# A change to a kernel

A Trainium2 kernel in raw Bass. Each change is traced through the code before it is run; then its result is given, and at the end why.

## The inputs

The reference program's inputs, by name, type and shape:

~~~text
x: float32 [3125, 128]
src: int32 [53125]
dst: int32 [53125]
edge_attr_4: float32 [53125, 4]
edge_type_64: int32 [53125]
L0_gnn_W_w: float32 [128, 128]
L0_gnn_W_b: float32 [128]
L0_gnn_a_w: float32 [4, 64]
L0_gnn_a_b: float32 [4]
L1_gnn_W: float32 [128, 128]
L2_gnn_agg_W: float32 [128, 128]
L2_gnn_agg_b: float32 [128]
L2_gnn_edge_W1: float32 [4, 128]
L2_gnn_edge_b1: float32 [128]
L2_gnn_edge_W2: float32 [128, 1]
L2_gnn_edge_b2: float32 [1]
L2_gnn_upd_W1: float32 [256, 128]
L2_gnn_upd_b1: float32 [128]
L2_gnn_upd_W2: float32 [128, 128]
L2_gnn_upd_b2: float32 [128]
L2_gnn_ln_g: float32 [128]
L2_gnn_ln_b: float32 [128]
L2_gnn_res_W: float32 [128, 128]
L3_gnn_W_self: float32 [128, 128]
L3_gnn_b_self: float32 [128]
L3_gnn_W_msg: float32 [128, 128]
L3_gnn_b_msg: float32 [128]
L3_gnn_rel_emb: float32 [64, 128]
~~~

## The kernel

This version passes the check below. Parts that the changes do not touch are left out, as marked.

~~~python
import concourse.bass as bass
from concourse import mybir
from contextlib import ExitStack
fp32 = mybir.dt.float32
bf16 = mybir.dt.bfloat16
fp32r = mybir.dt.float32r
i32 = mybir.dt.int32
ALU = mybir.AluOpType
ACT = mybir.ActivationFunctionType
AX = mybir.AxisListType.X
P = 128
F = 128
H = 4
FH = F // H
U = 4
ROW0 = F + H
KW = F + 2 * H
KB = 3
# ... lines 19 to 26 stand in the diff
NREL = 64
BIG = 1.0e30
PAD_DST = 1000000
SAFE_RANGE = 60.0
LN_EPS = 1e-5
SLOPE = 0.2
PAYS = 6
RBUF = 2
OBUF = 3
ABUF = 6
XBUF = 4
ACH = 5
CBUF = 6
RG = 3
RANK0 = 4096.0
def gnn_kernel(nc, ins, out):
    N = ins["x"].shape[0]
    E = ins["src"].shape[0]
    NB = -(-N // P)
    LASTR = N - (NB - 1) * P
    NN = NB * P
    GE = U * P
    NCH = -(-E // (16 * P)) * 16
    NG = NCH // U
    FULLP = E // GE
    REM = E - FULLP * GE
    CW = min(20, NCH)
    JN = NB + 1
    NT = NB * JN
    HT = JN // 2
    HW = HT * P
    NU = 2 * NB
    NBATCH = -(-NT // BT)
    BANKS = -(-NB // 4)
# ... lines 61 to 72 left out
    assert JN % 2 == 0 and NT % BT <= 3 and BANKS <= 7 and NG <= P and NCH <= 416 and NB <= 25 and CW % 2 == 0 and SETS >= 4
# ... lines 74 to 79 left out
    ACT2 = range(NB - (NB - HNB) // 2, NB)
    assert QNB and QNB <= ACT1[-1] and HNB < ACT2[0]
    def blocks(i):
        return range(4 * i, min(4 * i + 4, NB))
    def nodes(i):
        return slice(blocks(i)[0], blocks(i)[-1] + 1)
    def piece_of(i):
        return 0 if i < QBANK else 1 if i < HBANK else 2
    def cols(i):
        return slice(blocks(i)[0] * P, (blocks(i)[-1] + 1) * P)
    def width(i):
        return len(blocks(i)) * P
    def even(q):
        n, more = divmod(NB, BANKS)
        b = n * q + min(q, more)
        return range(b, b + n + (q < more))
    def even_cols(q):
        return slice(even(q)[0] * P, (even(q)[-1] + 1) * P)
    def even_width(q):
        return len(even(q)) * P
    def even_spot(b):
        q = [q for q in range(BANKS) if b in even(q)][0]
        return 4 * q + b - even(q)[0]
    def even_need(i):
        return 1 + [q for q in range(BANKS) if blocks(i)[-1] in even(q)][0]
# ... lines 105 to 119 stand in the diff
        return range(RG * g, min(RG * g + RG, NB))
    def kgroup(i):
        return range(KB * i, min(KB * i + KB, NB))
    tab = [nc.dram_tensor("tab0", (NN, ROW0), fp32, kind="Internal").ap()]
    tab += [nc.dram_tensor(f"tab{n}", (NN, F), fp32, kind="Internal").ap() for n in (1, 2, 3)]
    ndt = nc.dram_tensor("ndt", (NN, 2 * H), fp32, kind="Internal").ap()
    rows_d = nc.dram_tensor("rows_d", (2, NT * P), bf16, kind="Internal").ap()
    adj_d = nc.dram_tensor("adj_d", (BANKS, P, NB, 4 * P), bf16, kind="Internal").ap()
    crel_d = nc.dram_tensor("crel_d", (BANKS, NREL, 4 * P), fp32, kind="Internal").ap()
    rc_d = nc.dram_tensor("rc_d", (1, NN), fp32, kind="Internal").ap()
    ctx = ExitStack()
    with ctx:
        def sb(name, shape, dt=fp32):
            return ctx.enter_context(nc.sbuf_tensor(name, shape, dt))
        def sem(name):
            return ctx.enter_context(nc.semaphore(name))
        with ExitStack() as early:
            def shape_only(name, width):
                return early.enter_context(nc.sbuf_tensor(name, [P, width], fp32r))
            xh_r = shape_only("xh_r", 3200)
            identr_r = shape_only("identr_r", P)
            shape_only("kp_pad", 4950 - 3200 - P)
            shape_only("ring_pad", 6272)
            adjf_r = shape_only("adjf_r", 512 * XBUF)
            xl3_r = shape_only("xl3_r", 3200)
# ... lines 145 to 150 left out
        XT = sb("XT", [P, NN])
# ... lines 152 to 154 left out
        T1f = big[:, T1_0:T1_0 + NN]
        T1 = T1f.rearrange("p (b f) -> p b f", f=F)
        rcB = big[:, RC_0:RC_0 + NN]
        AG = big[:, AG_0:AG_0 + NN]
        SUMS = big[:, AG_0:AG_0 + NB * VW].rearrange("p (b k) -> p b k", k=VW)
        SPLIT = big[:, AG_0:AG_0 + NB * ROW0]
        NX = big[:, NX_0:NX_0 + NN].rearrange("p (b f) -> p b f", f=F)
# ... lines 162 to 173 left out
        XH = xh_r[:, 0:NN].rearrange("p (b f) -> p b f", f=F)
        XL = xl_r[:, 0:NN].rearrange("p (b f) -> p b f", f=F)
        XL3 = xl3_r[:, 0:NN].rearrange("p (b f) -> p b f", f=F)
# ... lines 177 to 198 left out
        far_row = ring[:, RBUF * HW:RBUF * HW + 2 * NT].bitcast(i32)
        far_sum = ring[:, RBUF * HW + 2 * NT:RBUF * HW + 4 * NT].bitcast(fp32)
# ... lines 201 to 203 left out
        adjf = adjf_r[:, :].rearrange("p (r n) -> p r n", r=XBUF)
        identr = identr_r[:, :]
        crel = ring[:, 9472:9472 + 4 * 4 * P].bitcast(fp32).rearrange("p (r n) -> p r n", r=2)
        crelT = ring[:, 11520:11520 + 4 * CT].bitcast(fp32).rearrange("p (r n) -> p r n", r=2)
        adj3 = ring[:, 0:3 * ACH * 4 * P].rearrange("p (r k n) -> p r k n", r=3, k=ACH)
        crel3 = ring[:, 7680:7680 + 4 * 4 * P].bitcast(fp32).rearrange("p (r n) -> p r n", r=2)
        vo = sb("vo", [P, 3 * BT * (VW + P)])
        vals = vo[:, 0:3 * BT * VW].rearrange("p (r t k) -> p r t k", r=3, t=BT)
        ohd = vo[:, 3 * BT * VW:3 * BT * (VW + P)].rearrange("p (r t k) -> p r t k", r=3, t=BT)
        adj3v = vo[:, 0:3 * ACH * 2 * P].bitcast(bf16).rearrange("p (r k n) -> p r k n", r=3, k=ACH)
        PAY = vo[:, 0:PAYS * JN * CW].bitcast(bf16).rearrange("p (r c k j) -> p r c k j", r=2, k=PAYS, j=JN)
        g_row = vo[:, 0:ROW0]
        g_vals = vo[:, 140:140 + VW]
        g_oh = vo[:, 280:280 + P]
        g_ohm = vo[:, 410:410 + P]
        g_dg = vo[:, 540:540 + H * P].rearrange("p (h e) -> p h e", h=H)
        g_nd = vo[:, 1060:1060 + 2 * H]
        g_rel = vo[:, 1070:1070 + F]
        g_m = vo[:, 1200:1200 + H]
        g_z = vo[:, 1210:1210 + H]
        g_lz = vo[:, 1220:1220 + H]
        g_w = vo[:, 1230:1230 + H]
        g_idx = vo[:, 1242:1243].bitcast(i32)
        g_dix = vo[:, 1244:1245].bitcast(i32)
# ... lines 228 to 233 stand in the diff
        SLr = sb("SLr", [P, 2, NT], bf16)
        SLd = vo[:, 1700:1700 + JN * BP].bitcast(bf16).rearrange("p (j b t) -> p j b t", j=JN, t=2)
        EWS = sb("EWS", [P, NT])
        SD = sb("SD", [P, 2, NCH])
        SI = vo[:, 0:2 * NCH].bitcast(i32).rearrange("p (k c) -> p k c", k=2)
        SS = vo[:, 2 * NCH:4 * NCH].bitcast(i32).rearrange("p (k c) -> p k c", k=2)
        TY = sb("TY", [P, NCH])
        EW = sb("EW", [P, NCH])
        rowsb = sb("rowsb", [4 * JN, 2, 2, P], bf16)
        crow = sb("crow", [NB, P])
        SDP = sb("SDP", [P, NB, 3, H], bf16)
        sdr = sb("sdr", [P, NB, H])
        iota_i = sb("iota_i", [P, P], i32)
        pcol_i = sb("pcol_i", [P, 1], i32)
        iota = sb("iota", [P, P])
        iotam = sb("iotam", [P, P])
        iotab = sb("iotab", [P, P], bf16)
        pcol = sb("pcol", [P, 1])
        pcolm = sb("pcolm", [P, 1])
        ident = sb("ident", [P, P])
        identb = sb("identb", [P, P], bf16)
        nidentb = sb("nidentb", [P, P], bf16)
        TRI = sb("TRI", [P, P], bf16)
        onesb = sb("onesb", [P, P], bf16)
# ... lines 258 to 302 left out
        S = sb("S", [4, U, P])
# ... lines 304 to 331 left out
        z = sb("z", [P, 2, BT, H])
        lz = sb("lz", [P, 2, BT, H])
# ... lines 334 to 343 left out
        PS = ctx.enter_context(nc.psum_tensor("PS", [P, 4096], fp32))
        def bank(i):
            return PS[:, 512 * i:512 * (i + 1)]
# ... lines 347 to 414 left out
        scattered = sem("scattered")
# ... lines 416 to 418 left out
        vals_ready = sem("vals_ready")
# ... lines 420 to 439 left out
        rel_mm = sem("rel_mm")
        adj_cp = sem("adj_cp")
        adjf_cp = sem("adjf_cp")
        identr_ready = sem("identr_ready")
        adj_io = [sem(f"adj_io{n}") for n in range(ABUF)]
        applied = sem("applied")
        acc = sem("acc")
        crel_cp = sem("crel_cp")
        crel_tr = sem("crel_tr")
        crelT_cp = sem("crelT_cp")
        crel_io = [sem(f"crel_io{n}") for n in range(2)]
        ag_ready = sem("ag_ready")
        post = sem("post")
        mm2 = sem("mm2")
        mm2_add = sem("mm2_add")
        silu2 = sem("silu2")
        xr = sem("xr")
        xr_add = sem("xr_add")
        upx = sem("upx")
        upx_cp = sem("upx_cp")
        up1 = sem("up1")
        up1_sum = sem("up1_sum")
        up1_act = sem("up1_act")
        up2 = sem("up2")
        g_done = sem("g_done")
# ... lines 465 to 471 stand in the diff
        out_done = sem("out_done")
        g_tab = sem("g_tab")
        passed = sem("passed")
        g_max = sem("g_max")
        g_max_i = sem("g_max_i")
        g_max_got = sem("g_max_got")
        g_max_mm = sem("g_max_mm")
        g_nodes = sem("g_nodes")
        g_self = sem("g_self")
        g_step = [sem(f"g_step{n}") for n in range(2)]
        g_idxs = [sem(f"g_idxs{n}") for n in range(2)]
        g_got = [sem(f"g_got{n}") for n in range(2)]
        g_exp = sem("g_exp")
        g_mm = [sem(f"g_mm{n}") for n in range(2)]
        g_own = sem("g_own")
        block = ctx.enter_context(nc.Block())
        W0_LOADS = 4
        W_LOADS = 16
        def row(v):
            return v.rearrange("(o f) -> o f", o=1).to_broadcast([P, v.shape[0]])
        def col(v):
            return v.rearrange("(f o) -> f o", o=1)
        def norm_wait(eng, n, piece=2):
            eng.wait_ge(norm_act, 3 * n - 2 + piece)
            if piece:
# ... lines 497 to 504 left out
        def gen_past(L):
            return sum(gen_total(n) for n in range(1, L))
        def batch_end(k):
            return min(BT * (k + 1), NT)
# ... lines 509 to 514 left out
        def widened(eng, s):
            acts = sum(1 for n in range(s + 1) if on_act(n))
# ... lines 517 to 531 left out
        def _(sp):
# ... lines 533 to 566 left out
            def row_load(k, h, sem_, to=rows):
                sp.dma_start(to[:, k, h % RBUF, :], rows_d[k:k + 1, h * HW:(h + 1) * HW].to_broadcast([P, HW])).then_inc(sem_[h % RBUF], 16)
# ... lines 569 to 591 left out
            with sp.If(general == 1):
                sp.dma_start(tab[0].rearrange("(b p) f -> p b f", p=P), T0[:, :, :]).then_inc(g_tab, 16)
# ... lines 594 to 596 left out
            sp.dma_start(rc_d.rearrange("o (b p) -> (o b) p", p=P), crow[:, :]).then_inc(rc_out, 16)
            sp.wait_ge(rc_out, 16)
            sp.dma_start(rcB, rc_d.to_broadcast([P, NN])).then_inc(rc_out, 16)
            for q in range(BANKS):
                w = even_width(q)
                for b in range(NB):
                    s = q * NB + b
                    sp.wait_ge(adj_cp, s + 1)
                    sp.dma_start(adj_d[q][:, b, 0:w], adj[:, s % ABUF, 0:w]).then_inc(adj_io[s % ABUF], 16)
                sp.wait_ge(crel_cp, q + 1)
                sp.dma_start(crel_d[q][:, 0:w], crel[0:NREL, q % 2, 0:w]).then_inc(crel_io[q % 2], 16)
            with sp.If(general == 1):
                norm_wait(sp, 1)
                sp.dma_start(tab[1].rearrange("(b p) f -> p b f", p=P), X[:, :, :]).then_inc(g_tab, 16)
            for r in range(ABUF):
                sp.wait_ge(adj_io[r], adj_stored(r))
            for r in range(2):
                sp.wait_ge(crel_io[r], crel_stored(r))
            sp.wait_ge(applied, BANKS * NB)
            for h in range(NU):
                if h >= RBUF:
                    sp.wait_ge(hots_src, 2 * NU + h - RBUF + 1)
                row_load(0, h, row_in[0])
                if h == RBUF - 1:
                    for i in range(BANKS):
# ... lines 622 to 628 stand in the diff
                    n = q * NCK + i
                    c0, c1 = i * ACH, min(i * ACH + ACH, NB)
                    if n == 3:
                        norm_wait(sp, 3)
                    if n >= CBUF:
                        m = n - CBUF
                        widened(sp, m // NCK * NB + min(m % NCK * ACH + ACH, NB) - 1)
                    sp.dma_start(chunk(n)[:, 0:c1 - c0, 0:w], adj_d[q][:, c0:c1, 0:w]).then_inc(adj_io[n % CBUF], 16)
                if q >= 2:
                    sp.wait_ge(acc, BANKS + q - 1)
                sp.dma_start(crel3[0:NREL, q % 2, 0:w], crel_d[q][:, 0:w]).then_inc(crel_io[q % 2], 16)
            with sp.If(general == 1):
                norm_wait(sp, 4)
                sp.dma_start(tab[3].rearrange("(b p) f -> p b f", p=P), X[:, :, :]).then_inc(g_tab, 16)
            for piece, (b0_, b1_) in enumerate(PIECES):
                norm_wait(sp, 5, piece)
                b1_ = min(b1_, NB - 1)
                sp.dma_start(out[b0_ * P:b1_ * P, :].rearrange("(b p) f -> p b f", p=P), X[:, b0_:b1_, :]).then_inc(out_done, 16)
            sp.dma_start(out[(NB - 1) * P:N, :], X[0:LASTR, NB - 1, :]).then_inc(out_done, 16)
            sp.wait_ge(out_done, 16 * 4)
        @block.gpsimd
        def _(pool):
            G = nc.gpsimd
            G.iota(iota_i[:, :], pattern=[[1, P]], base=0, channel_multiplier=0).then_inc(iotas, 1)
            G.iota(m16_i[:, :], pattern=[[0, P // 16], [1, 16]], base=0, channel_multiplier=0).then_inc(iotas, 1)
            G.iota(pcol_i[:, :], pattern=[[0, 1]], base=0, channel_multiplier=1).then_inc(iotas, 1)
            G.iota(thr_i[:, :], pattern=[[P, NB]], base=0, channel_multiplier=0).then_inc(iotas, 1)
            pool.wait_ge(consts, 1)
            G.memset(attr[MAIN:P, :], 0.0).then_inc(pool_consts, 1)
            pool.wait_ge(pool_consts, 1)
            G.memset(zeros[:, :], 0.0).then_inc(pool_consts, 1)
            G.memset(onesb[:, :], 1.0).then_inc(pool_consts, 1)
            G.memset(SLc[:, :, :, :], 0.0).then_inc(pool_consts, 1)
            G.memset(attrS[:, :, ATT:ATW], 1.0).then_inc(pool_consts, 1)
            pool.wait_ge(iotas, 4)
            G.tensor_copy(IJ[:, :], iota_i[:, 1:JN + 1]).then_inc(pool_consts, 1)
            G.tensor_copy(IB, iota_i[:, 1:NB + 1].unsqueeze(2).to_broadcast([P, NB, CW])).then_inc(pool_consts, 1)
            pool.wait_ge(base_ready, 1)
            pool.wait_ge(fields_ready, 1)
            for b in range(NB):
                at = pool.value_load(cbi[0:1, b:b + 1], min_val=0, max_val=NCH - CW)
                G.tensor_copy(Wk[:, b, :, :], comb[:, 0:2, bass.ds(at, CW)])
                G.tensor_copy(Wp[:, b, 0, :, :, :], comb[:, 2:5, bass.ds(at, CW)].rearrange("p k c -> p c k").unsqueeze(3).to_broadcast([P, CW, 3, 2])).then_inc(win_cp, 1)
            pool.wait_ge(attr_tr, 4)
            G.tensor_copy(IN, iota_i[:, :].unsqueeze(2).to_broadcast([P, P, CW])).then_inc(pool_consts, 1)
            for h in range(2):
                cs = slice(16 * HALF[h][0], 16 * (HALF[h][-1] + 1))
                pool.wait_ge(ew_act, 3 * h + 2)
                G.tensor_tensor(ewr[:, cs], EW[:, cs], ewp[:, 0, cs], ALU.subtract).then_inc(ew_sub, 1)
                pool.wait_ge(ew_act, 3 * h + 3)
                pool.wait_ge(ew_sub, 2 * h + 1)
                G.tensor_tensor(ewp[:, 2, cs], ewr[:, cs], ewp[:, 1, cs], ALU.subtract).then_inc(ew_sub, 1)
                pool.wait_ge(ew_sub, 2 * h + 2)
                for b in (range(0, EARLY), range(EARLY, NB))[h]:
                    at = pool.value_load(cbi[0:1, b:b + 1], min_val=0, max_val=NCH - CW)
                    G.tensor_copy(Wp[:, b, 1, :, :, :], ewp[:, :, bass.ds(at, CW)].rearrange("p k c -> p c k").unsqueeze(3).to_broadcast([P, CW, 3, 2])).then_inc(win_ew, 1)
            pool.wait_ge(place_done, NB)
            G.memset(vals[:, :, :, ROW0:VW], 1.0).then_inc(ones_col, 1)
            general = general_of(pool)
            def sums_gather(L):
                wide = ROW0 if L == 0 else F
                kind, ago = min(L, 1), max(L - 1, 0) * NCH
                with pool.Fori(0, NCH) as c:
                    pool.wait_ge(g_idxs[kind], c + (ago + 1))
                    pool.sem_inc(passed, 1)
                    G.indirect_dma_start(g_row[:, 0:wide], None, tab[L],
                                         bass.IndirectOffsetOnAxis(ap=g_idx[:, 0:1], axis=0)).then_inc(g_got[kind], 16)
                    if L == 0:
                        G.indirect_dma_start(g_nd, None, ndt,
                                             bass.IndirectOffsetOnAxis(ap=g_dix[:, 0:1], axis=0)).then_inc(g_got[kind], 16)
                    if L == 3:
                        G.indirect_dma_start(g_rel, None, ins["rel_emb"],
                                             bass.IndirectOffsetOnAxis(ap=g_dix[:, 0:1], axis=0)).then_inc(g_got[kind], 16)
            with pool.If(general == 1):
                pool.wait_ge(g_tab, 16)
                with pool.Fori(0, NCH) as c:
                    pool.wait_ge(g_max_i, c + 1)
                    pool.sem_inc(passed, 1)
                    G.indirect_dma_start(g_row, None, tab[0],
                                         bass.IndirectOffsetOnAxis(ap=g_idx[:, 0:1], axis=0)).then_inc(g_max_got, 16)
                pool.wait_ge(g_tab, 32)
                sums_gather(0)
                pool.wait_ge(wk_ready, BANKS)
                pool.wait_ge(own_done, 1)
                pool.wait_ge(g_self, 1)
                G.tensor_tensor(NX.rearrange("p b (h f) -> p b h f", h=H), T0[:, :, 0:F].rearrange("p b (h f) -> p b h f", h=H),
                                wself[:, :, :].unsqueeze(3).to_broadcast([P, NB, H, FH]), ALU.mult).then_inc(g_self, 1)
            with pool.If(general == 1):
                pool.wait_ge(g_tab, 48)
                sums_gather(1)
            pool.wait_ge(rel_mm, BANKS * NB)
            pool.wait_ge(ohs_ready, BANKS * JN)
            G.iota(far_row, pattern=[[0, NB], [P, JN]], base=P, channel_multiplier=0).then_inc(far_step, 1)
            pool.wait_ge(far_step, 1)
            G.iota(far_row.rearrange("p (b j) -> p b j", j=JN)[:, :, NB], pattern=[[P, NB]], base=P, channel_multiplier=0).then_inc(far_step, 1)
            pool.wait_ge(far_step, 2)
            G.tensor_copy(far_sum, far_row).then_inc(far_step, 1)
            pool.wait_ge(far_step, 3)
            G.tensor_tensor(far_sum, far_sum, SLr[:, 0, :], ALU.add).then_inc(far_step, 1)
            pool.wait_ge(far_step, 4)
            G.tensor_scalar(far_sum, far_sum, float(NN - 1), None, ALU.min).then_inc(far_step, 1)
            pool.wait_ge(far_step, 5)
# ... lines 731 to 743 stand in the diff
                norm_wait(pool, 3, piece_of(i))
                G.tensor_tensor(T1[:, nodes(i), :], T1[:, nodes(i), :],
                                lng[:, :].unsqueeze(1).to_broadcast([P, len(blocks(i)), F]), ALU.mult).then_inc(g_done, 1)
            with pool.If(general == 1):
                pool.wait_ge(g_tab, 64)
                sums_gather(3)
        KEY0 = REST - (-BANKS // 2)
        NSTEP = max(NB + 3, KEY0 + KGROUPS + 2)
        def turn_steps(n):
            return [m for m in (2 * (n - REST), 2 * (n - REST) + 1) if 0 <= m < BANKS]
        def key_steps(n):
            t = n - KEY0
            return [(part, t - part) for part in range(3) if 0 <= t - part < KGROUPS]
        key_at = {}
        for n in range(NSTEP):
            for step in key_steps(n):
                key_at[step] = len(key_at) + 1
        KEYS = 3 * KGROUPS
        TWICE = max(NB - 2, KEY0 + KGROUPS - 1)
        def hid(n):
            r = n % 8
            return kp[:, 2 * r * GE:2 * (r + 1) * GE].bitcast(fp32)
        def pieces_by(b):
            return 2 * SB * (b - 1) // (NB - 2) if b >= 2 else 0
        def row_step(q):
# ... lines 769 to 775 left out
        def _(act):
# ... lines 777 to 781 left out
            for n, (r0, r1) in enumerate(ROWS):
# ... lines 783 to 879 left out
            def hots_widened(k, turn):
                n = len(batch(k))
                act.wait_ge(hots_dst, turn * NBATCH + k + 1)
                if k >= 3:
                    act.wait_ge(scattered, turn * NT + batch_end(k - 3))
                C.copy(ohd[:, k % 3, 0:n, :], ohb[:, k % 3, 0:n, :]).then_inc(hots_wide, 1)
            for n in range(NSTEP):
# ... lines 887 to 892 left out
                for m in turn_steps(n):
                    act.wait_ge(xt_tr, m + 1)
                    C.copy(XT[:, cols(m)], bank(m % 4)[:, 0:width(m)]).then_inc(xt_ready, 1)
# ... lines 896 to 913 left out
            def own_values(k):
                each = -(-NB * H // NBATCH)
                for n in range(k * each, min(k * each + each, NB * H)):
# ... lines 917 to 919 left out
                    o = C.activation(NX[:, b, f * FH:(f + 1) * FH], T0[:, b, f * FH:(f + 1) * FH], ACT.Copy, scale=wself[:, b, f:f + 1])
                    if f == H - 1 and (b % 4 == 3 or b == NB - 1):
                        o.then_inc(wk_ready, 1)
            def sums_copy(b):
                act.wait_ge(scattered, (b + 1) * JN)
                C.copy(SUMS[:, b, :], bank(6 + b % 2)[:, 0:VW]).then_inc(sums_cp, 1)
            for k in range(NBATCH):
                n = len(batch(k))
                act.wait_ge(z_ready, k + 1)
                if k >= 3:
                    act.wait_ge(scattered, batch_end(k - 3))
                C.activation(vals[:, k % 3, 0:n, F:ROW0], lz[:, k % 2, 0:n, :], ACT.Exp, bias=negc[:, 0:1]).then_inc(w_ready, 1)
                own_values(k)
                if k + 1 < NBATCH:
                    hots_widened(k + 1, 0)
                for b in range(NB):
                    if k == ((b + 1) * JN - 1) // BT + 2:
                        sums_copy(b)
            for b in range(NB):
                if NBATCH <= ((b + 1) * JN - 1) // BT + 2:
# ... lines 940 to 947 left out
            def deviations(n, h):
                s = slice(*((0, HNB), (HNB, NB))[h])
                act.wait_ge(var_ready, 2 * n - 1 + h)
                C.activation(rstd[:, s], mb[:, s], ACT.Sqrt, bias=eps[:, 0:1], scale=1.0 / F).then_inc(std_ready, 1)
            def scaled_rows(dst, some):
                for b in some:
                    o = C.activation(dst[:, b, :], NX[:, b, :], ACT.Identity, bias=shift[:, b:b + 1], scale=rstd[:, b:b + 1])
# ... lines 955 to 961 left out
            def copy_xt(n):
                for i in range(HBANK, BANKS):
                    act.wait_ge(xt_tr, BANKS * n + i + 1)
                    C.copy(XT[:, cols(i)], PS[:, cols(i)]).then_inc(xt_act, 1)
# ... lines 966 to 1000 left out
                    act.wait_ge(adj_mm, s + 1)
                    if s >= XBUF:
                        act.wait_ge(applied, s - XBUF + 1)
                    C.copy(adjf[:, s % XBUF, 0:w], bank(s % 3)[:, 0:w]).then_inc(adjf_cp, 1)
                    if s >= ABUF:
                        act.wait_ge(adj_io[s % ABUF], 16 * (s // ABUF))
                    C.copy(adj[:, s % ABUF, 0:w], bank(s % 3)[:, 0:w]).then_inc(adj_cp, 1)
                    if q == 0 and b % 2 == 0 and HBANK - 1 + b // 2 < BANKS:
                        round_rows(1, HBANK - 1 + b // 2)
                    if q and b == 4:
                        rel_rows(q - 1)
                act.wait_ge(rel_mm, (q + 1) * NB)
                C.copy(crelT[:, q % 2, 0:w // 2], bank(5 + q % 2)[:, 0:w // 2]).then_inc(crelT_cp, 1)
            rel_rows(BANKS - 1)
            normalise(2, X)
            copy_xt(1)
            for i in range(BANKS):
                act.wait_ge(mm2_add, i + 1)
                C.activation(T1[:, nodes(i), :], NX[:, nodes(i), :], ACT.Silu).then_inc(silu2, 1)
            split(1, T1, lambda i: act.wait_ge(silu2, i + 1))
            act.wait_ge(rows2_out, 16 * BANKS)
            for i in range(BANKS):
                act.wait_ge(upx, i + 1)
                act.wait_ge(xp_rest, BANKS + i + 1)
                C.activation(T1f[:, cols(i)], PS[:, cols(i)], ACT.Identity, bias=bu1[:, 0:1]).then_inc(upx_cp, 1)
# ... lines 1026 to 1037 stand in the diff
                if k:
                    far_scaled(k - 1)
                if k < NB:
                    o = C.activation(bias3[:, k, :], bmsg[:, :], ACT.Copy, scale=cnt[:, k:k + 1])
                    if k == NB - 1:
                        o.then_inc(bias3_step, 1)
            far_scaled(NBATCH - 1)
            for i in range(BANKS):
                act.wait_ge(up1_sum, i + 1)
                C.activation(T1f[:, cols(i)], T1f[:, cols(i)], ACT.Silu).then_inc(up1_act, 1)
            normalise(3, T1)
            normalise(4, X)
            for i in range(BANKS):
                round_rows(4, i)
            copy_xt(2)
            for s in range(BANKS * NB):
                if on_act(s):
                    to, raw = to_widen(act, s)
                    C.copy(to, raw).then_inc(wide_act, 1)
            normalise(5, X)
        @block.vector
        def _(dve):
            done = [0]
            V = nc.vector
            def link(instr):
# ... lines 1063 to 1118 left out
            for k, n in enumerate((48, 80, 96)):
# ... lines 1120 to 1206 left out
            def slot_weights(b):
                dve.wait_ge(slots_cp, b + 1)
                v = bank(5 + b % 2)[:, 3 * JN:6 * JN].rearrange("p (k j) -> p j k", k=3)
                V.tensor_reduce(EWS[:, b * JN:(b + 1) * JN], v, AX, ALU.add).then_inc(ews_done, 1)
            def edge_hots(h, k, turn):
                dve.wait_ge(row_in[k][h % RBUF], 16 * ((turn * NU + h) // RBUF + 1))
                if h >= OBUF:
                    past = (h - OBUF + 1) * HT
                    dve.wait_ge(gathered_up, NT + near_until(past) if turn else past)
                raw = rows0 if turn == 0 and h < RBUF else rows
                V.tensor_scalar(ohT[:, k, h % OBUF, :], raw[:, k, h % RBUF, :], pcolm[:, 0:1], None, ALU.is_equal).then_inc(hots_src, 1)
            def dst_hots(k, turn):
                n = len(batch(k))
                if k >= 3:
                    dve.wait_ge(hots_wide, turn * NBATCH + k - 2)
                t = batch(k)
# ... lines 1223 to 1226 left out
            def first_need(h):
                return max(0, (HT * h) // BT - 4)
            def units_at(k):
                return [h for h in range(NU) if first_need(h) == k]
            FIRST = [h for h in units_at(0) if HT * h < 2 * BT]
# ... lines 1232 to 1265 left out
            full = big[:, 5200:5200 + NT]
# ... lines 1267 to 1285 left out
            def gathered(k, c0, c1):
                n = len(batch(k))
                a = -(-n // 3)
                v = PS[:, (k % 3) * 1024:(k % 3) * 1024 + 512 * a].rearrange("p (a m) -> p a m", a=a)
# ... lines 1290 to 1308 left out
            def own_from(i):
                return ((blocks(i)[-1] + 1) * JN - 1) // BT + 3
# ... lines 1311 to 1316 left out
            for k in range(NBATCH):
                n = len(batch(k))
                a = -(-n // 3)
                dve.wait_ge(gathered_up, batch_end(k))
# ... lines 1321 to 1328 left out
                if k + 1 < NBATCH:
                    dst_hots(k + 1, 0)
                dve.wait_ge(w_ready, k + 1)
                va = vals[:, k % 3, 0:n, :].rearrange("p (a i) m -> p a i m", a=a)
                V.tensor_tensor(va[:, :, :, 0:F].rearrange("p a i (h f) -> p a i h f", h=H),
                                gathered(k, 0, F).rearrange("p a i (h f) -> p a i h f", h=H),
                                va[:, :, :, F:ROW0].unsqueeze(4).to_broadcast([P, a, n // a, H, FH]), ALU.mult).then_inc(vals_ready, 1)
                for i in range(BANKS):
                    own_group(i, k - own_from(i))
            for i in range(BANKS):
                for step in range(max(0, NBATCH - own_from(i)), len(OWN)):
                    own_group(i, step)
            dve.sem_inc(own_done, 1)
            def sums(L):
# ... lines 1343 to 1348 left out
                if L == 1:
                    dve.wait_ge(g_own, 1)
                    for i in range(BANKS):
                        o = V.tensor_copy(AG[:, cols(i)], PS[:, cols(i)])
# ... lines 1353 to 1356 left out
                with dve.Fori(0, NCH) as c:
                    m = dve.snap(c * (K + 2 * NB))
                    if L == 0:
                        V.tensor_scalar(g_dcl, SD[:, 1, bass.ds(c, 1)], float(N - 1), None, ALU.min).then_inc(g_step[kind], 1)
# ... lines 1361 to 1363 left out
                    if L == 3:
                        V.tensor_copy(g_dix, TY[:, bass.ds(c, 1)])
                    V.tensor_copy(g_idx, SD[:, 0, bass.ds(c, 1)]).then_inc(g_idxs[kind], 1)
# ... lines 1367 to 1380 left out
                    elif L == 2:
                        V.tensor_scalar(g_vals[:, 0:F], g_row[:, 0:F], EW[:, bass.ds(c, 1)], None, ALU.mult).then_inc(g_step[kind], 1)
                    else:
                        V.tensor_tensor(g_vals[:, 0:F], g_row[:, 0:F], g_rel, ALU.add).then_inc(g_step[kind], 1)
                    with dve.Fori(0, NB) as w:
                        V.tensor_scalar(g_oh, iota[:, :], thr[:, bass.ds(w, 1)], SD[:, 1, bass.ds(c, 1)], ALU.add, ALU.is_equal).then_inc(g_step[kind], 1)
                        dve.wait_ge(g_mm[kind], c * NB + w + (max(L - 1, 0) * NCH * NB + 1))
                        V.tensor_tensor(into[:, bass.ds(w * wide, wide)], into[:, bass.ds(w * wide, wide)], bank(0)[:, 0:wide], ALU.add).then_inc(g_step[kind], 1)
# ... lines 1389 to 1393 left out
            with dve.If(general == 1):
# ... lines 1395 to 1397 left out
                with dve.Fori(0, NCH) as c:
                    m = dve.snap(c * (4 * NB + 4))
                    V.tensor_copy(g_idx, SD[:, 0, bass.ds(c, 1)]).then_inc(g_max_i, 1)
# ... lines 1401 to 1403 left out
                    with dve.Fori(0, NB) as w:
                        V.tensor_scalar(g_oh, iota[:, :], thr[:, bass.ds(w, 1)], SD[:, 1, bass.ds(c, 1)], ALU.add, ALU.is_equal).then_inc(g_max, 1)
# ... lines 1406 to 1410 left out
                        V.tensor_tensor(mxf[:, bass.ds(w * H, H)], mxf[:, bass.ds(w * H, H)], g_m, ALU.max).then_inc(g_max, 1)
# ... lines 1412 to 1433 left out
            def psum4(i):
                return PS[:, cols(i)].rearrange("p (b f) -> p b f", f=F)
# ... lines 1436 to 1453 left out
            def normalise(dst, *steps):
# ... lines 1455 to 1469 left out
                def scale(h):
# ... lines 1471 to 1474 left out
                if steps:
                    pipeline(steps, {HBANK - 1: [lambda: variance(0), lambda: scale(0)]})
                    variance(1)
                else:
# ... lines 1479 to 1481 left out
                    scale(0)
                dve.wait_ge(scale_ready, 2 * n - 1)
                apply(range(ACT1[-1] + 1, HNB))
                scale(1)
                dve.wait_ge(scale_ready, 2 * n)
                apply(range(HNB, ACT2[0]))
            def copy_xt(n):
                for i in range(HBANK):
                    dve.wait_ge(xt_tr, BANKS * n + i + 1)
                    V.tensor_copy(XT[:, cols(i)], PS[:, cols(i)]).then_inc(xt_dve, 1)
# ... lines 1492 to 1544 left out
                V.tensor_tensor(NX[:, nodes(i), :], psum4(i), bagg[:, :].unsqueeze(1).to_broadcast([P, len(blocks(i)), F]), ALU.add).then_inc(mm2_add, 1)
            split(1, T1)
            for i in range(BANKS):
                dve.wait_ge(silu2, i + 1)
                dve.wait_ge(xr, i + 1)
                V.tensor_tensor(NX[:, nodes(i), :], psum4(i), bu2[:, :].unsqueeze(1).to_broadcast([P, len(blocks(i)), F]), ALU.add).then_inc(xr_add, 1)
            loose(V.tensor_tensor(X[:, :, :], X[:, :, :], lnb[:, :].unsqueeze(1).to_broadcast([P, NB, F]), ALU.add))
            def sums_out2(q):
                dve.wait_ge(scattered, NT + JN * (blocks(q)[-1] + 1))
                if q == 0:
                    dve.wait_ge(rc_out, 32)
                V.tensor_tensor(AG[:, cols(q)], bank(6 + q % 2)[:, 0:width(q)], rcB[:, cols(q)], ALU.mult).then_inc(ag_ready, 1)
            def sums_at(k):
                return [q for q in range(BANKS) if k == (JN * (blocks(q)[-1] + 1) - 1) // BT + 3]
            for h in units_at(0):
                edge_hots(h, 0, 1)
            dst_hots(0, 1)
            for k in range(NBATCH):
                n = len(batch(k))
                a = -(-n // 3)
                if k:
                    for h in units_at(k):
                        edge_hots(h, 0, 1)
                if k + 1 < NBATCH:
                    dst_hots(k + 1, 1)
# ... lines 1570 to 1576 stand in the diff
            for q in range(BANKS):
                if (JN * (blocks(q)[-1] + 1) - 1) // BT + 3 >= NBATCH:
                    sums_out2(q)
            with dve.If(general == 1):
                sums(2)
            def hidden_sum(i):
                dve.wait_ge(up1, i + 1)
                V.tensor_tensor(T1f[:, cols(i)], PS[:, cols(i)], T1f[:, cols(i)], ALU.add).then_inc(up1_sum, 1)
            def hidden_ahead(i):
                for k in range(i + 2, BANKS if i == HBANK - 1 else i + 3):
                    if i < HBANK:
                        hidden_sum(k)
            def add_update(i):
                dve.wait_ge(up2, i + 1)
                return loose(V.tensor_tensor(NX[:, nodes(i), :], psum4(i), NX[:, nodes(i), :], ALU.add))
            for i in range(2):
                hidden_sum(i)
            normalise(T1, hidden_ahead, add_update, stats)
            def add_xb(i):
                dve.wait_ge(g_done, i + 1)
                return loose(V.tensor_tensor(NX[:, nodes(i), :], T1[:, nodes(i), :], X[:, nodes(i), :], ALU.add))
            normalise(X, add_xb, stats)
            for i in range(BANKS):
                dve.wait_ge(xp_top, 2 * BANKS + i + 1)
                V.tensor_tensor(XL3[:, nodes(i), :], X[:, nodes(i), :], XH[:, nodes(i), :].bitcast(fp32), ALU.subtract).then_inc(xp_rest, 1)
# ... lines 1602 to 1610 left out
            for s in range(BANKS * NB):
                if not on_act(s):
                    to, raw = to_widen(dve, s)
                    V.tensor_copy(to, raw).then_inc(wide_dve, 1)
# ... lines 1615 to 1630 left out
        def _(pe):
# ... lines 1632 to 1679 left out
            def rank_sums(b):
# ... lines 1681 to 1684 left out
                to = bank(5 + b % 3)
                T.matmul(to[:, 0:JC], TRI[:, :], OH[:, g % 2, i, :, 0:NB], start=True, stop=False, skip_group_check=True)
                out4 = to[:, 0:JC].rearrange("p (k c j) -> p k c j", c=4, j=NB)
# ... lines 1688 to 1691 left out
                for k in range(CG - 1):
                    later = 4 * (CG - 1 - k)
                    o = T.matmul(to[:, 4 * (k + 1) * NB:JC].rearrange("p (c j) -> p c j", j=NB), onesb[:, :],
# ... lines 1695 to 1747 left out
            def keys(i):
# ... lines 1749 to 1753 left out
                for k, b in enumerate(kgroup(i)):
                    to = bank(i % 4)[:, k * KW:(k + 1) * KW]
                    T.matmul(to, XT[:, b * P:(b + 1) * P], W0[:, :], start=k == 0, stop=False, skip_group_check=True)
                    o = T.matmul(to, onesb[0:3, :], b0p[:, :], start=False, stop=False, skip_group_check=True)
# ... lines 1758 to 1807 left out
            def gather0(k):
                if k >= 3:
                    pe.wait_ge(vals_ready, k - 2)
                for i, t in enumerate(batch(k)):
                    h, l = t // HT, t % HT
                    pe.wait_ge(hots_src, 2 * h + 2)
                    to = spot(k, i)
                    for part in range(3):
                        T.matmul(PS[:, to:to + ROW0], ohT[:, 0, h % OBUF, l * P:(l + 1) * P], KP[:, source(t), part, :],
                                 start=part == 0, stop=part == 2)
                    T.matmul(PS[:, to + ROW0:to + ROW0 + 3 * H], ohT[:, 1, h % OBUF, l * P:(l + 1) * P],
                             SDP[:, t // JN, :, :].rearrange("p t h -> p (t h)"), start=True, stop=True).then_inc(gathered_up, 1)
            def scatter0(k):
                pe.wait_ge(hots_wide, k + 1)
                pe.wait_ge(vals_ready, k + 1)
                for i, t in enumerate(batch(k)):
# ... lines 1824 to 1826 left out
                    T.matmul(bank(6 + b % 2)[:, 0:VW], ohd[:, k % 3, i, :], vals[:, k % 3, i, :],
                             start=j == 0, stop=j == JN - 1).then_inc(scattered, 1)
# ... lines 1829 to 1840 left out
            for k in range(NBATCH):
                if k + 2 < NBATCH:
# ... lines 1843 to 1845 left out
            def sums(L):
                kind, K, past = min(L, 1), gen_own(L), gen_past(L)
                if L == 1:
# ... lines 1849 to 1851 left out
                    for b in range(NB):
                        o = T.transpose(PS[:, b * P:(b + 1) * P], X[:, b, :], ident[:, :])
# ... lines 1854 to 1874 left out
            def build(s):
# ... lines 1876 to 1889 left out
                for d, blk in enumerate(both):
# ... lines 1891 to 1896 left out
                for d, blk in enumerate(both):
# ... lines 1898 to 1911 left out
            def apply1(s):
# ... lines 1913 to 1919 left out
                to = bank(3 + q % 2)
                for part, xs in enumerate((XH, XL)):
                    o = T.matmul(to[:, 0:w], xs[:, b, :], adjf[:, s % XBUF, 0:w], start=b == 0 and part == 0, stop=False, skip_group_check=True)
                o.then_inc(applied, 1)
                if b == NB - 1:
                    if q == 0:
                        pe.wait_ge(identr_ready, 1)
                    for d, blk in enumerate(even(q)):
                        for xs in (XH, XL):
                            o = T.matmul(to[:, d * P:(d + 1) * P], xs[:, blk, :], identr, start=False, stop=False, skip_group_check=True)
# ... lines 1930 to 1942 left out
            def dense(dst_sem, wait, terms):
                for i in range(BANKS):
                    wait(i)
                    for b in blocks(i):
                        for k, (lhs, rhs) in enumerate(terms):
                            o = T.matmul(PS[:, b * P:(b + 1) * P], lhs[:, b * P:(b + 1) * P], rhs,
                                         start=k == 0, stop=k == len(terms) - 1)
                    o.then_inc(dst_sem, 1)
            def x_transposed(n):
                for i in range(BANKS):
                    if i in (0, QBANK, HBANK):
                        norm_wait(pe, 2 * n, piece_of(i))
                    for b in blocks(i):
                        o = T.transpose(PS[:, b * P:(b + 1) * P], X[:, b, :], ident[:, :])
                    o.then_inc(xt_tr, 1)
            def sums1_wait(i):
                pe.wait_ge(ag_ready, (even_need(i) if i < 3 else BANKS))
                if i >= 5:
                    pe.wait_ge(crelT_cp, BANKS)
                if i == 0:
                    pe.wait_ge(rc_cp, 1)
            dense(post, sums1_wait, [(AG, W1[:, :])])
            x_transposed(1)
            dense(mm2, lambda i: xt_wait(pe, 1, i), [(XT, Wagg[:, :])])
            dense(xr, lambda i: pe.wait_ge(mm2_add, i + 1), [(XT, Wres[:, :])])
            for i in range(BANKS):
                pe.wait_ge(xr_add, i + 1)
                T.matmul(PS[:, cols(i)], Wu1[:, 0, :], XT[:, cols(i)], start=True, stop=True).then_inc(upx, 1)
            pe.wait_ge(upx_cp, BANKS)
# ... lines 1972 to 1998 stand in the diff
            for k in range(NBATCH):
                if k + 2 < NBATCH:
                    gather2(k + 2)
                scatter2(k)
            with pe.If(general == 1):
                sums(2)
            def hidden(i):
                pe.wait_ge(ag_ready, 1 * BANKS + (i + 1 if i < 6 else BANKS))
                T.matmul(PS[:, cols(i)], Wu1[:, 1, :], AG[:, cols(i)], start=True, stop=True).then_inc(up1, 1)
            for i in range(2):
                hidden(i)
            for i in range(BANKS):
                if i + 2 < BANKS:
                    hidden(i + 2)
                pe.wait_ge(up1_act, i + 1)
                for b in blocks(i):
                    o = T.matmul(PS[:, b * P:(b + 1) * P], T1f[:, b * P:(b + 1) * P], Wu2[:, :], start=True, stop=True)
                o.then_inc(up2, 1)
            x_transposed(2)
            dense(xr, lambda i: xt_wait(pe, 2, i), [(XT, WsT[:, :])])
            pe.wait_ge(xr_add, 2 * BANKS)
            pe.wait_ge(xp_rest, 3 * BANKS)
            for q in range(BANKS):
                w = even_width(q)
                to = bank(6 + q % 2)
                if q >= 2:
                    pe.wait_ge(ag_ready, 2 * BANKS + q - 1)
                for b in range(NB):
                    s = q * NB + b
                    widened(pe, s)
                    for part, xs in enumerate((XH, XL3)):
                        o = T.matmul(to[:, 0:w], xs[:, b, :], adjf[:, s % XBUF, 0:w], start=b == 0 and part == 0, stop=False, skip_group_check=True)
                    o.then_inc(applied, 1)
                pe.wait_ge(crel_io[q % 2], crel_stored(q % 2) + 16 * (q // 2 + 1))
                T.matmul(to[:, 0:w], rel[:, :], crel3[0:NREL, q % 2, 0:w], start=False, stop=True, skip_group_check=True).then_inc(acc, 1)
# ... lines 2034 to 2058 left out
~~~

## The check

Each version is built for the chip and then run in the instruction-level simulator with its race detector on. The run must end, and the outputs must be finite and agree with the reference within bounds. A version can fail by a data race, a semaphore race, a deadlock, NaN or inf, wrong values, a read of memory that it has not written, or a refusal by the build. The simulator fills memory that was never written with NaN and refuses most reads of bytes that still belong to an earlier tile.

## Change 1, to the kernel above

~~~diff
--- before.py
+++ after.py
@@ -19,8 +19,7 @@
 VW = ROW0 + 1
 GW = 160
 BT = 6
-FAR = 2
-GBUF = 4
+FSEM = 4
 ATT = 96
 ATK = ATT + 3
 ATW = ATK + 1
@@ -105,15 +104,14 @@
     def batch(k):
         return range(BT * k, min(BT * k + BT, NT))
     def near(k):
-        return batch(k)[:BT - FAR] if len(batch(k)) == BT else batch(k)
+        return batch(k)[:BT - 1 - k % 2] if k >= 3 and len(batch(k)) == BT else batch(k)
     def far(k):
         return batch(k)[len(near(k)):]
+    FBUF = min(8, (NN - 192 * BT - NT) // F)
+    far_tiles = [t for k in range(NBATCH) for t in far(k)]
+    far_at = {t: f for f, t in enumerate(far_tiles)}
     def near_until(t):
-        return sum(1 for k in range(NBATCH) for n in near(k) if n < t)
-    def far_batches(k):
-        return sum(1 for n in range(k + 1) if len(far(n)))
-    def far_uses(k):
-        return sum(1 for n in range(k % 3, k + 1, 3) if len(far(n)))
+        return t - sum(1 for n in far_tiles if n < t)
     def source(t):
         return t % JN if t % JN < NB else t // JN
     def trio(g):
@@ -228,6 +226,7 @@
         g_dcl = vo[:, 1246:1247]
         mx = vo[:, 1300:1300 + NB * H].rearrange("p (b h) -> p b h", h=H)
         nodeE = vo[:, 1410:1410 + NB * 2 * H].rearrange("p (b k) -> p b k", k=2 * H)
+        far_rows = XT[:, 1152 + NT:1152 + NT + FBUF * F].rearrange("p (r f) -> p r f", f=F)
         SLr2 = XT[:, 1152:1152 + NT].bitcast(bf16).rearrange("p (t d) -> p t d", d=2)
         ohb = XT[:, 0:1152].bitcast(bf16).rearrange("p (r t k) -> p r t k", r=3, t=BT)
         SLc = sb("SLc", [P, 3, JN, BP], bf16)
@@ -465,7 +464,7 @@
         bias3_step = sem("bias3_step")
         rows2_out = sem("rows2_out")
         far_step = sem("far_step")
-        far_in = [sem(f"far_in{n}") for n in range(3)]
+        far_in = [sem(f"far_in{n}") for n in range(FSEM)]
         far_ready = sem("far_ready")
         wide_act = sem("wide_act")
         wide_dve = sem("wide_dve")
@@ -622,7 +621,7 @@
                         sp.wait_ge(silu2, i + 1)
                         sp.dma_start(tab[2].rearrange("(b p) f -> p b f", p=P)[:, nodes(i), :], T1[:, nodes(i), :]).then_inc(rows2_out, 16)
             sp.wait_ge(gathered_up, NT + near_until(NT))
-            sp.wait_ge(far_ready, far_batches(NBATCH - 1))
+            sp.wait_ge(far_ready, len(far_tiles))
             for q in range(BANKS):
                 w = even_width(q)
                 for i in range(NCK):
@@ -731,13 +730,14 @@
             G.tensor_copy(far_row, far_sum).then_inc(far_step, 1)
             pool.wait_ge(far_step, 6)
             pool.wait_ge(rows2_out, 16 * BANKS)
-            for k in range(NBATCH):
-                if len(far(k)):
-                    if k >= 3:
-                        pool.wait_ge(scattered, NT + batch_end(k - 3))
-                    for t in far(k):
-                        G.indirect_dma_start(vals[:, k % 3, t - BT * k, 0:F], None, tab[2],
-                                             bass.IndirectOffsetOnAxis(ap=far_row[:, t:t + 1], axis=0)).then_inc(far_in[k % 3], 16)
+            pool.wait_ge(upx, BANKS)
+            for f, t in enumerate(far_tiles):
+                if f >= FBUF:
+                    pool.wait_ge(scattered, NT + far_tiles[f - FBUF] + 1)
+                if f >= FSEM:
+                    pool.wait_ge(far_in[f % FSEM], 16 * (f // FSEM))
+                G.indirect_dma_start(far_rows[:, f % FBUF, :], None, tab[2],
+                                     bass.IndirectOffsetOnAxis(ap=far_row[:, t:t + 1], axis=0)).then_inc(far_in[f % FSEM], 16)
             with pool.If(general == 1):
                 sums_gather(2)
             for i in range(BANKS):
@@ -1026,12 +1026,11 @@
             act.wait_ge(upx, BANKS)
             slots_twice(range(0, NB))
             def far_scaled(k):
-                if len(far(k)):
-                    act.wait_ge(far_in[k % 3], 16 * FAR * far_uses(k))
-                    for t in far(k):
-                        v = vals[:, k % 3, t - BT * k, 0:F]
-                        o = C.activation(v, v, ACT.Copy, scale=EWS[:, t:t + 1])
-                    o.then_inc(far_ready, 1)
+                for t in far(k):
+                    f = far_at[t]
+                    act.wait_ge(far_in[f % FSEM], 16 * (f // FSEM + 1))
+                    v = far_rows[:, f % FBUF, :]
+                    C.activation(v, v, ACT.Copy, scale=EWS[:, t:t + 1]).then_inc(far_ready, 1)
             act.wait_ge(cnt_ready, 1)
             for k in range(NBATCH):
                 hots_widened(k, 1)
@@ -1570,7 +1569,7 @@
                 t = near(k)
                 n = len(t)
                 dve.wait_ge(gathered_up, NT + near_until(t[-1] + 1))
-                V.tensor_tensor(vals[:, k % 3, 0:n, 0:F], bank(k % GBUF)[:, 0:n * F].rearrange("p (i f) -> p i f", f=F),
+                V.tensor_tensor(vals[:, k % 3, 0:n, 0:F], PS[:, (k % 3) * 1024:(k % 3) * 1024 + n * F].rearrange("p (i f) -> p i f", f=F),
                                 EWS[:, t[0]:t[-1] + 1].unsqueeze(2).to_broadcast([P, n, F]), ALU.mult).then_inc(vals_ready, 1)
                 for q in sums_at(k):
                     sums_out2(q)
@@ -1972,27 +1971,29 @@
             pe.wait_ge(xp_low, BANKS)
             pe.wait_ge(xp_mid, BANKS)
             def gather2(k):
-                if k >= GBUF:
-                    pe.wait_ge(vals_ready, NBATCH + k - GBUF + 1)
+                if k >= 3:
+                    pe.wait_ge(vals_ready, NBATCH + k - 2)
                 for i, t in enumerate(near(k)):
                     h, l = t // HT, t % HT
                     pe.wait_ge(hots_src, 2 * NU + h + 1)
-                    to = 512 * (k % GBUF) + i * F
+                    to = (k % 3) * 1024 + i * F
                     for part in range(3):
                         o = T.matmul(PS[:, to:to + F], ohT[:, 0, h % OBUF, l * P:(l + 1) * P], XP[:, source(t), part, :],
                                      start=part == 0, stop=part == 2)
                     o.then_inc(gathered_up, 1)
+            def rows_of(k, i, t):
+                return far_rows[:, far_at[t] % FBUF, :] if t in far_at else vals[:, k % 3, i, 0:F]
             def scatter2(k):
                 pe.wait_ge(hots_wide, NBATCH + k + 1)
                 pe.wait_ge(vals_ready, NBATCH + k + 1)
-                if len(far(k)):
-                    pe.wait_ge(far_ready, far_batches(k))
                 for i, t in enumerate(batch(k)):
                     b, j = t // JN, t % JN
                     q = b // 4
                     if j == 0 and b % 4 == 0 and q >= 2:
                         pe.wait_ge(ag_ready, 1 * BANKS + q - 1)
-                    T.matmul(bank(6 + q % 2)[:, (b % 4) * P:(b % 4 + 1) * P], vals[:, k % 3, i, 0:F], ohd[:, k % 3, i, :],
+                    if t in far_at:
+                        pe.wait_ge(far_ready, far_at[t] + 1)
+                    T.matmul(bank(6 + q % 2)[:, (b % 4) * P:(b % 4 + 1) * P], rows_of(k, i, t), ohd[:, k % 3, i, :],
                              start=j == 0, stop=j == JN - 1).then_inc(scattered, 1)
             gather2(0)
             gather2(1)
~~~

### Trace

1. Hunks in order.
 - Constants: `FAR`, `GBUF` go; `FSEM = 4` comes.
 - Helpers: `near` takes a whole batch for k < 3, then 5 or 4 tiles. `far_tiles`, `far_at`, `FBUF` are new; `near_until` is recast.
 - `far_rows` is a new view of `XT` after `SLr2`.
 - `far_in`: 3 semaphores become 4.
 - SP waits `far_ready` at `len(far_tiles)`.
 - Pool: waits `upx`, then issues one indirect DMA per far tile into a ring of `FBUF` rows.
 - ACT: `far_scaled` scales each row in place with one `far_ready` increment per tile.
 - DVE: the near product reads PSUM at `(k % 3) * 1024`.
 - PE: `gather2` uses three bank pairs; `scatter2` picks `far_rows` or `vals` and waits `far_ready` per tile.

2. Sizes. `XH = xh_r[:, 0:NN]` with 3200 columns and `NB <= 25` fit NB = 25: NN = 3200, JN = 26, HT = 13, NT = 650, NBATCH = 109, BANKS = 7. The last batch holds 650 - 648 = 2 tiles, so it is all near. Batches 3 to 107 have 1 far tile when k is even and 2 when odd: 53 odd, 52 even, 158 in all. `FBUF = min(8, (3200 - 1152 - 650) // 128)` = min(8, 10) = 8.

3. Does `far_rows` overlap a view of `XT`? `ohb` holds columns 0 to 1151 (3·6·128 bf16 = 1152 words), `SLr2` 1152 to 1801, `far_rows` 1802 to 2825 of 3200. The printed views are disjoint. Views in the omitted declarations are not visible.

4. Who last read these columns as `XT`? PE reads them in `dense(xr, ...)` and then in `T.matmul(PS[:, cols(i)], Wu1[:, 0, :], XT[:, cols(i)], ...).then_inc(upx, 1)`. The TensorE page of the Trainium skill states that MATMULs start and complete in program order, so `pool.wait_ge(upx, BANKS)` covers every such read, and through PE's own waits the copies that wrote `XT`. The increment is on the matmul itself. Can this new wait stall in a cycle? `upx` needs `xr_add`, which needs `silu2` and `xr`; no printed wait in that chain needs Pool's far loop. It closes.

5. Far ring on Pool. f = 0: tile 23 (batch 3, 4 near: 18 to 21, far 22, 23), so precisely f = 0 is tile 22 and f = 1 tile 23; f = 2 is tile 29 of batch 4. f = 8 waits `scattered` at 650 + 22 + 1. `scattered` grows by one per tile in PE order, and turn 0 left 650, so this means tile 22's matmul has finished reading slot 0. That matmul itself waited `far_ready`, so the in-place ACT write is earlier too. f = 157 waits on f = 149 likewise.

6. Can `far_in` be met by mixed increments? f = 4 uses semaphore 0 and first waits 16·1, the full count of f = 0. Each semaphore therefore has one DMA in flight, as the DMA page of the Trainium skill asks. ACT waits `16 * (f // FSEM + 1)`: 16 for f = 0, 32 for f = 4, and 16·40 for f = 157 (157 // 4 = 39). The full count means all data landed.

7. `far_ready`. Each ACT activation adds 1 in f order; tile t needs `far_at[t] + 1`. For tile 22 that is 1. The input and output of the activation are the same fp32 `[P, 128]` view, and the scale is `EWS[:, t:t + 1]`, as before. `rows_of` gives PE fp32 stationary rows against fp32 `ohd`; same dtypes as `vals`. Every slot read was filled by its own DMA, and the unwritten far slots of `vals` are never selected.

8. PSUM for gathers. Pairs are banks 0-1, 2-3, 4-5; scatter uses 6-7. With n = 6 the spots run 0 to 767: tile 3 ends at 511, tile 4 starts at 512, so no matmul crosses a bank. DVE reads 768 contiguous floats as its one PSUM input. Banks 4 and 5 are new here: were they free? `pe.wait_ge(upx_cp, BANKS)` ensures ACT has read every `upx` bank. Reuse: `gather2(3)` waits `vals_ready` at 109 + 1, which is batch 0 of turn 1; `gather2(108)` waits 109 + 106, batch 105. Both are the same pair's previous user. Afterwards `hidden(0)` follows the last `scatter2`, which waited for the last product.

9. Is `vals[:, k % 3]` overwritten while `scatter2(k - 3)` reads it? On PE `gather2(k)` is issued in loop trip k - 2, after `scatter2(k - 3)`. DVE waits `gathered_up` for all near tiles of k, whose completion follows that scatter in program order. For k = 3: `near_until(22)` = 22, so 672; correct, as tiles 0 to 21 are all near. For k = 4 the last near tile is 28: 29 - 2 = 27. PE has then counted 18 + 4 + 5 = 27.

10. Deadlock question. Unit h = 3 is made in DVE trip 39 // 6 - 4 = 2 and waits for 13 near tiles; tile 12 is in batch 2, gathered in PE trip 0 with no `vals_ready` wait. A middle unit, h = 24: trip 48, past = 286, last tile 285 in batch 47. `gather2(47)` needs product 44 and `scatter2(44)`, both ahead of DVE trip 48. For the far tile of batch 44, ACT scales in its trip 45 after `hots_widened(45, 1)`, which needs `scattered` only through batch 42 and `dst_hots(45)` from DVE trip 44. Pool's slot for it needs a tile eight far places earlier, about five batches back. In every case the dependency runs to earlier batches. h = 49, the last: trip 102, past = 611, tile 610 in batch 101; ahead of trip 102.

11. SP reuse of `ring`. `far_row` in it is read by the far DMAs; `far_ready` at 158 implies all completed. `gathered_up` at 650 + 492 implies all row one-hots done. The chunks placed in `vo` come at n ≥ 3 behind `norm_wait(sp, 3)`, which follows the hidden layer and hence the last scatter.

12. End of `far_rows`. `copy_xt(2)` waits on `xt_tr` from `x_transposed(2)`, issued on PE after `scatter2`, so the reads are complete. The general path's `sums(2)` comes after the PE loop, and Pool's printed gather there uses `g_row` in `vo`, not this region.

13. Builder limits. One semaphore more; no SBUF is added, since the view lives in `XT`. `FAR` and `GBUF` might still be named in omitted lines; that cannot be seen. `far_batches` and `far_uses` vanish from all printed places.

14. Weighing. No printed line gives a fault. The riskiest new access is the indirect DMA into `far_rows` over live `XT`; `pool.wait_ge(upx, BANKS)` closes its first use and `pool.wait_ge(scattered, NT + far_tiles[f - FBUF] + 1)` its reuse. The residual doubt is an omitted alias or omitted use of a removed name. The forecast is a pass.

Verdict before the run: it passes the check (chance of passing: 87 in 100).

### Result

The version passed the check. It also gave the right result on a Trainium2 chip.

## Why change 1 passed

A near version failed with a data race:

~~~text
RaceCondition: Single-core race (core 0)
WRITE(XT) without proper synchronization with prior op READ(XT) which is PE instruction #6244, but this WRITE is only synchronized with PE instructions through #6229. The current op is SDMA packets on SWDGE queue 0 (qPoolDynamic) engines 0,1,2,3,4,5,6,7,8,9,10,11,12,13,14,15 (#0 on engine 0).
Prior Instruction I-19607 :  PE Matmult out=[dt.float32@PS_set+1792:[[4096, 128], [1, 128]]] in=[dt.float32@Wres_set:[[128, 128], [1, 128]], dt.float32@XT_set+1792:[[3200, 128], [1, 128]]] start_tensor_calc=True stop_tensor_calc=True tile_size=(128, 128) tile_position=(0, 0) 
[cut]
~~~

From that version to this one:

~~~diff
--- before.py
+++ after.py
@@ -20,5 +20,4 @@
 GW = 160
 BT = 6
-FBUF = 8
 FSEM = 4
 ATT = 96
@@ -106,7 +105,8 @@
         return range(BT * k, min(BT * k + BT, NT))
     def near(k):
-        return batch(k)[:BT - 1 - k % 2] if len(batch(k)) == BT else batch(k)
+        return batch(k)[:BT - 1 - k % 2] if k >= 3 and len(batch(k)) == BT else batch(k)
     def far(k):
         return batch(k)[len(near(k)):]
+    FBUF = min(8, (NN - 192 * BT - NT) // F)
     far_tiles = [t for k in range(NBATCH) for t in far(k)]
     far_at = {t: f for f, t in enumerate(far_tiles)}
@@ -731,4 +731,5 @@
             pool.wait_ge(far_step, 6)
             pool.wait_ge(rows2_out, 16 * BANKS)
+            pool.wait_ge(upx, BANKS)
             for f, t in enumerate(far_tiles):
                 if f >= FBUF:
~~~

The change moves the far rows from `vals` into `far_rows`, a view of `XT` that starts at column 1152 + 650 = 1802. The place most likely to break is the first DMA into each slot, because PE still reads `XT` in the `Wres` and `Wu1` matmuls. The older guard, `pool.wait_ge(rows2_out, 16 * BANKS)`, reaches back only through `silu2` and `mm2_add` to the `mm2` matmuls. The line that keeps it right is `pool.wait_ge(upx, BANKS)`: `upx` is incremented by the last matmuls that read the old `XT`, and the Trainium skill states that MATMULs complete in program order.

The near version lacked that wait. Its message names an SWDGE write to `XT` against a PE read of `Wres` and `XT` at 1792, which is block 14. The write was ordered only through #6229, and the read is #6244, 15 later. That fits #6229 being the last `mm2` matmul and block 14 the fifteenth of `xr`. Columns 1792 to 1919 meet slot 0, which begins at 1802. Reuse of a slot is covered separately by `pool.wait_ge(scattered, NT + far_tiles[f - FBUF] + 1)`. The near version was not run on a chip as far as is shown.

The trace in hindsight. The forecast was right, and step 4 decided it by tying the last `XT` reads to `upx`. It did not show that `rows2_out` alone falls short, which the message now does.

One slip: step 5 says "f = 0: tile 23", where the value is tile 22, and the same sentence corrects it. The other counts hold on recount: 158 far tiles, `FBUF` 8, columns 1802 to 2825, 672 for k = 3, 27 for k = 4, 492 near tiles.

Step 11's "chunks placed in `vo` come at n ≥ 3" rests on the unprinted `chunk`. Steps 3 and 13 left open an unseen alias and a leftover `FAR` or `GBUF`; the pass settles both for this build and this input.

To carry over. When a DMA target moves into a buffer that an earlier phase reads, find the last read of those columns and check that what the issuing queue waits for implies that read complete, as an increment on that read's own instruction does or, where it is a matmul, one on a later matmul, since a wait tied to an earlier phase may stop short.
